# A change to a kernel

A Trainium2 kernel in raw Bass. Each change is traced through the code before it is run; then its result is given, and at the end why.

## The inputs

From the reference program:

~~~python
kernel_name = 'mk_xattn_ffn_d1_seqx_r8_6a6c9f'
~~~

The reference program's inputs, by name, type and shape:

~~~text
x: float32 [16, 256, 128]
ctx_1024: float32 [16, 1601, 128]
mask_BxS2_ik0: int32 [16, 1601]
L0_xattn_Wq: float32 [128, 128]
L0_xattn_bq: float32 [128]
L0_xattn_Wk: float32 [128, 128]
L0_xattn_bk: float32 [128]
L0_xattn_Wv: float32 [128, 128]
L0_xattn_bv: float32 [128]
L0_ffn_norm_scale: float32 [128]
L0_ffn_w_router: float32 [8, 128]
L0_ffn_w_up: float32 [8, 512, 128]
L0_ffn_w_down: float32 [8, 128, 256]
~~~

## The kernel

This version passes the check below. Parts that the changes do not touch are left out, as marked.

~~~python
from contextlib import ExitStack
import concourse.bass as bass
from concourse import mybir
F32 = mybir.dt.float32
F32R = mybir.dt.float32r
I32 = mybir.dt.int32
U32 = mybir.dt.uint32
ALU = mybir.AluOpType
ACT = mybir.ActivationFunctionType
AX = mybir.AxisListType
P = 128
LN_EPS = 1e-5
# ... lines 13 to 16 left out
BANK = 512
def wait(eng, sem, value):
    if not isinstance(value, int) or value > 0:
        eng.wait_ge(sem, value)
def xattn_moe(nc, x, ctx_rows, ctx_cols, mask, wq_t, wk_t, wv, bq, bk, bv, norm_scale, w_router_t,
              w_up_t, w_down_t, out):
    B, SQ, D = x.shape
    SK = ctx_rows.shape[1]
    E, _, H2 = w_up_t.shape
    H = H2 // 2
    QT = SQ // P
    UNITS = B * QT
    SCORE_CHUNKS = 4
    CW = -(-SK // SCORE_CHUNKS)
    CW += CW % 2
    SKE = SCORE_CHUNKS * CW
    TOK = B * SQ
    KT = -(-SK // P)
    TAIL = SK - (KT - 1) * P
    GROUPS = -(-KT // 4)
# ... lines 37 to 39 left out
    PAIRS = B // 2
    RING = 4
    TOP_K = 2
    FIRST_UNITS = UNITS * 3 // 4
# ... lines 44 to 50 left out
    W = D + 2
    KEPT = 8
# ... lines 53 to 67 left out
    x_tiles = x.rearrange("b (p t) d -> b p t d", t=QT)
# ... lines 69 to 74 left out
    with st:
# ... lines 76 to 85 left out
        wv_sb = sb("wv_sb", [P, D])
# ... lines 87 to 96 left out
        ident = sb("ident", [P, P])
# ... lines 98 to 101 left out
        x_in = sb("x_in", [P, 2, QT, D])
# ... lines 103 to 119 left out
        probs_t = attention[:, SKE + 2 * SK:SKE + 2 * SK + KT * P]
# ... lines 121 to 127 left out
        o_t = sb("o_t", [P, 2, P])
# ... lines 129 to 131 left out
        ve2 = sb("ve2", [P, 2])
# ... lines 133 to 139 left out
        xnt = sb("xnt", [P, 2, P])
# ... lines 141 to 143 left out
        sdiff = sb("sdiff", [P, 1])
        e2 = sb("e2", [P, 2, 1])
# ... lines 146 to 149 left out
        kept = sb("kept", [P, KEPT, TOP_K, W])
# ... lines 151 to 155 left out
        before = sb("before", [P, P])
# ... lines 157 to 188 left out
        ps = st.enter_context(nc.psum_tensor("ps", [P, 8, BANK], F32))
        ps_scores = ps[:, 0:SCORE_CHUNKS, 0:CW]
        ps_turn = ps[:, 4:6, :]
        ps_o = ps[:, 6, :]
        ps_misc = ps[:, 7, :]
        RANK = 384
# ... lines 195 to 201 left out
        s_x = [sem(f"x_loaded{j}") for j in range(2)]
# ... lines 203 to 205 left out
        s_ctxt_low = sem("ctxt_low")
# ... lines 207 to 217 left out
        s_xb = sem("x_plus_bv_ready")
# ... lines 219 to 225 left out
        s_scores = sem("scores_ready")
        s_turned = sem("probs_turned")
        s_pv = sem("pv_done")
        s_attn = sem("attn_ready")
# ... lines 230 to 232 left out
        s_rt = sem("rt_ready")
        s_logits = sem("logits_ready")
# ... lines 235 to 240 left out
        s_pt_act = sem("probs_t_by_act")
        s_ot = sem("o_t_ready")
        s_xtc = sem("xt_copied")
        s_wqkc = sem("query_key_product_copied")
        s_rtc = sem("rt_copied")
        s_e2 = sem("e2_ready")
# ... lines 247 to 253 left out
        s_max = sem("max_done")
# ... lines 255 to 257 left out
        s_gtc = sem("gt_split")
# ... lines 259 to 263 left out
        s_st1 = sem("ln1_stats")
        s_mv1 = sem("ln1_moments")
        s_ve1 = sem("ln1_var_eps")
        s_rs1 = sem("ln1_rstd")
        s_xn1 = sem("xn1_ready")
        s_st2 = sem("ln2_stats")
        s_mv2 = sem("ln2_moments")
        s_ve2 = sem("ln2_var_eps")
        s_rs2 = sem("ln2_rstd")
        s_coef = sem("ln2_coefficients_ready")
        s_mm = sem("minus_mean_ready")
        s_xn2 = sem("xn2_ready")
        s_lg = sem("logits_read")
        s_top = sem("top_ready")
        s_sd = sem("sdiff_ready")
# ... lines 279 to 281 left out
        s_gates = sem("gates_ready")
# ... lines 283 to 288 left out
        s_spot = sem("spots_marked")
# ... lines 290 to 294 left out
        def is_unit(u):
            return not isinstance(u, int) or 0 <= u < UNITS
        def is_block(m):
            return not isinstance(m, int) or 0 <= m < NB
        def run(eng, slot, before_steps, step):
            for u in range(UNITS - 1):
                slot(u // 4, u % 4)
            before_steps()
            for m in range(NB + 3):
                step(m)
                if m in LATE_SLOTS:
                    u = UNITS - 1 + LATE_SLOTS.index(m)
                    slot(u // 4, u % 4)
        def sent(eng, m):
            if m >= 0:
# ... lines 310 to 326 stand in the diff
                sp.dma_start(ctx_sb[0:TAIL, j, KT - 1], ctx_rows[b][(KT - 1) * P:SK]).then_inc(s_ctx[j], 16)
            def load_expert(e):
                wait(sp, s_wup_low, e)
                sp.dma_start(wup_in[:].unsqueeze(1), w_up_t[bass.ds(e, 1)].rearrange("e d h -> d e h")).then_inc(s_wup, 16)
                sp.dma_start(wdn_sb[:, bass.ds(e, 1)],
                             w_down_t[bass.ds(e, 1)].rearrange("e (c p) d -> p e c d", p=P)).then_inc(s_wdn, 16)
# ... lines 333 to 338 stand in the diff
                sp.dma_start(dst, src).then_inc(s_consts, 16)
            load(0, 1)
            load_expert(0)
            for b in range(2, B):
# ... lines 343 to 356 left out
            def scattered(units):
                for r in range(KEPT):
                    sp.wait_ge(s_scat[r], 16 * TOP_K * len(range(r, units, KEPT)))
# ... lines 360 to 373 left out
            def load_parts(u, n):
# ... lines 375 to 378 left out
                if u == 0:
                    sp.wait_ge(s_exp, UNITS)
                    sp.wait_ge(s_pv, UNITS)
# ... lines 382 to 389 left out
            for m in range(NB):
# ... lines 391 to 394 left out
                if 0 <= n < FIRST_UNITS // CH:
# ... lines 396 to 398 left out
            for u in range(FIRST_UNITS, UNITS, CH):
                load_parts(u, CH)
            for n in range(STORED_EARLY, UNITS // CH):
                store(n)
            sp.wait_ge(s_stored, 16 * UNITS // CH)
        N_CONSTS = 4 * 16
        @block.gpsimd
        def _(pool):
            def make_xb(i, j):
                b = 2 * i + j
                pool.wait_ge(s_x[j], 16 * (i + 1))
                wait(pool, s_base, QT * (b - 1))
                wait(pool, s_xn2, QT * (b - 1))
                for t in range(QT):
                    last = pool.tensor_tensor(x1[:, 2 * j + t], x_in[:, j, t], bv_rows[:], ALU.add)
                last.then_inc(s_xb, 1)
            def rstd_of_x(i, j):
# ... lines 416 to 430 stand in the diff
                    pool.wait_ge(s_ve2, u)
                    wait(pool, s_xn2, u - 2)
                    wait(pool, s_base, u - 2)
                    pool.tensor_tensor(rstd2[:, j], ve2[:], minus_half[:], ALU.pow).then_inc(s_rs2, 1)
                    pool.wait_ge(s_rs2, u)
# ... lines 436 to 438 left out
            def count_batch(b):
# ... lines 440 to 448 left out
            def name_results(b):
                r = 2 * b % KEPT
                pool.wait_ge(s_xn2, 2 * b + 2)
                pool.iota(kept[:, r:r + 2, :, D].bitcast(I32), pattern=[[TOP_K, 2], [1, TOP_K]], base=2 * b * TOP_K,
                          channel_multiplier=TOP_K * UNITS).then_inc(s_ids, 1)
            def scatter(n):
                u, c = n // TOP_K, n % TOP_K
                b = u // 2
                if n % (2 * TOP_K) == 0:
                    pool.wait_ge(s_place, b + 1)
                    pool.wait_ge(s_ids, b + 1)
                    pool.wait_ge(s_gates, u + 2)
                pool.indirect_dma_start(rows_in, bass.IndirectOffsetOnAxis(ap=place[:, c, u:u + 1], axis=0),
                                        kept[:, u % KEPT, c], None).then_inc(s_scat[u % KEPT], 16)
# ... lines 463 to 465 left out
            pool.memset(ident[:], 0.0).then_inc(s_pool, 1)
# ... lines 467 to 483 left out
            pool.iota(limit_i[:], pattern=[[REGION, E], [P, UNITS]], base=0, channel_multiplier=0).then_inc(s_tables, 1)
# ... lines 485 to 491 left out
            pool.iota(filler[:, :, D].bitcast(I32), pattern=[[P, FILLS]], base=TOP_K * TOK,
# ... lines 493 to 500 left out
            pool.tensor_copy(regions[:], regions_i[:]).then_inc(s_tables, 1)
            pool.wait_ge(s_tables, 14)
            pool.tensor_copy(before_r[:], before[:]).then_inc(s_tables, 1)
# ... lines 504 to 521 stand in the diff
                                        blk_y[:, m % YR], None).then_inc(s_sent[m % XR], 16)
            for u in range(UNITS - 1):
                slot(u)
            for u, m in enumerate(LATE_SLOTS):
                if m < 3:
                    slot(UNITS - 1 + u)
            for m in range(NB):
# ... lines 529 to 537 stand in the diff
                send_result(m)
        @block.scalar
        def _(act):
            act.wait_ge(s_pool, 3)
            act.activation(warm[:], minus_half[:, 0:1], ACT.Exp)
# ... lines 543 to 545 left out
            def prep_xt(i, j):
                b = 2 * i + j
                act.wait_ge(s_xt, b + 1)
                wait(act, s_gt, b)
                act.activation(xt_sb[:], ps_misc[:, 0:SQ], ACT.Copy).then_inc(s_xtc, 1)
            def norm_unit(u):
                act.wait_ge(s_coef, u + 1)
                if u >= KEPT:
                    act.wait_ge(s_scat[u % KEPT], 16 * TOP_K * (u // KEPT))
                act.activation(kept[:, u % KEPT, :, 0:D], x1[:, u % RING:u % RING + 1].broadcast_to([P, TOP_K, D]),
                               ACT.Identity, bias=shift2[:, u % 2, 1:2], scale=rstd2[:, u % 2, 1:2]).then_inc(s_xn2, 1)
            def add_skip(u):
                act.activation(base_all[:, u], x1[:, u % RING], ACT.Identity, bias=shift2[:, u % 2, 0:1],
                               scale=scale2[:, u % 2]).then_inc(s_base, 1)
            def exp_unit(i, k):
                u = 4 * i + k
                act.wait_ge(s_ebias, u + 1)
                wait(act, s_turned, GROUPS * (u - 1))
# ... lines 564 to 602 stand in the diff
                wait(act, s_scores, QT * (b - 1))
                act.activation(ctxt_high[:, j, 0:SK], ctxt_in[:], ACT.Copy).then_inc(s_ctxt_high, 1)
            def split_up_weights(e):
                act.wait_ge(s_wup, 16 * (e + 1))
                if e == 0:
                    act.wait_ge(s_consts, N_CONSTS)
                act.activation(wup_high[:, bass.ds(e, 1)], wup_in[:].unsqueeze(1), ACT.Copy,
                               scale=norm_col[:]).then_inc(s_wup_high, 1)
            prep_xt(0, 0)
            split_ctxt(0, 0)
            exp_unit(0, 0)
            split_ctxt(0, 1)
            def block_xt(m):
                act.wait_ge(s_bxt, m + 1)
                wait(act, s_up, m - 1)
                act.activation(xt_high[:, m % 2], ps[:, 0, 0:P], ACT.Copy).then_inc(s_xt_high, 1)
            def step(m):
# ... lines 620 to 625 left out
                if is_block(m - 2):
                    act.wait_ge(s_ht, m - 1)
                    wait(act, s_down, m - 3)
                    act.activation(hid_t[:, m % 2], ps[:, 4 + m % 2, 0:HC * P], ACT.Copy).then_inc(s_htc, 1)
# ... lines 630 to 637 left out
        def _(dve):
            def take_waits(n):
                dve.memset(spare[:, n:n + 1], 0.0)
            def ln1_stats(i, j):
                dve.wait_ge(s_x[j], 16 * (i + 1))
                for t in range(QT):
                    last = dve.bn_stats(st1[:, t], x_in[:, j, t])
                last.then_inc(s_st1, 1)
            def ln1_moments(i, j):
                dve.wait_ge(s_st1, 2 * i + j + 1)
                take_waits(0)
                for t in range(QT):
                    last = dve.bn_aggr(mv1[:, t], st1[:, t])
                last.then_inc(s_mv1, 1)
            def ln1_var(i, j):
                dve.wait_ge(s_mv1, 2 * i + j + 1)
                dve.tensor_scalar(ve1[:], mv1[:, :, 1], LN_EPS, None, ALU.add).then_inc(s_ve1, 1)
            def ln1_norm(i, j):
                b = 2 * i + j
                dve.wait_ge(s_rs1, b + 1)
                wait(dve, s_xt, b - 1)
                for t in range(QT):
# ... lines 660 to 670 stand in the diff
            def query_bias(i, j):
                b = 2 * i + j
                dve.wait_ge(s_xn1, b + 1)
                wait(dve, s_ebias, QT * (b - 1))
                take_waits(5)
                for t in range(QT):
                    last = dve.tensor_tensor_reduce(out=xn1_wqbk[:, t], in0=xn1[:, j, t], in1=wqbk_rows[:], scale=1.0, scalar=0.0,
                                                    op0=ALU.mult, op1=ALU.add, accum_out=qbk[:, j, t:t + 1])
                last.then_inc(s_qbk, 1)
            def maximum(i, k):
                u = 4 * i + k
                j = k // 2
                dve.wait_ge(s_scores, u + 1)
# ... lines 684 to 686 left out
                dve.tensor_tensor_reduce(out=scores.rearrange("p (c w) -> p c w", c=SCORE_CHUNKS), in0=ps_scores,
                                         in1=mbias[:, j].rearrange("p (c w) -> p c w", c=SCORE_CHUNKS), scale=1.0,
                                         scalar=LOWEST, op0=ALU.add, op1=ALU.max,
                                         accum_out=smax[:, k:k + 1]).then_inc(s_max, 1)
            def bias_sum(i, k):
                u = 4 * i + k
                j = k // 2
                dve.wait_ge(s_max, u + 1)
                dve.wait_ge(s_qbk, 2 * i + j + 1)
                dve.tensor_scalar(smax2[:, k:k + 1], smax[:, k:k + 1], qbk[:, j, k % 2:k % 2 + 1], -SCALE, ALU.add,
                                  ALU.mult).then_inc(s_max2, 1)
            def bias(i, k):
                u = 4 * i + k
                dve.wait_ge(s_max2, u + 1)
                dve.scalar_tensor_tensor(ebias[:, k:k + 1], qbk[:, k // 2, k % 2:k % 2 + 1], SCALE, smax2[:, k:k + 1],
                                         ALU.mult, ALU.add).then_inc(s_ebias, 1)
            def post_sum(i, kk):
                u = 4 * i + kk
                r = kk % RING
                dve.wait_ge(s_exp, u + 1)
                dve.reciprocal(rsum[:, r:r + 1], esum[:, r:r + 1]).then_inc(s_rsum, 1)
            def post(i, kk):
                u = 4 * i + kk
                r = kk % RING
                dve.wait_ge(s_rsum, u + 1)
                dve.wait_ge(s_attn, u + 1)
                dve.wait_ge(s_xb, (2 * i + kk // 2 + 1))
                dve.scalar_tensor_tensor(x1[:, r], ps_o[:, 0:D], rsum[:, r:r + 1], x1[:, r], ALU.mult,
                                         ALU.add).then_inc(s_x1, 1)
            def ln2_stats(i, kk):
                u = 4 * i + kk
                dve.wait_ge(s_x1, u + 1)
                dve.bn_stats(st2[:], x1[:, kk % RING]).then_inc(s_st2, 1)
            def ln2_moments(i, kk):
                dve.wait_ge(s_st2, 4 * i + kk + 1)
                wait(dve, s_mm, 4 * i + kk)
                take_waits(2)
                dve.bn_aggr(mv2[:], st2[:]).then_inc(s_mv2, 1)
# ... lines 725 to 730 stand in the diff
                wait(dve, s_coef, u)
                dve.tensor_scalar(minus_mean[:], mv2[:, 0:1], -1.0, None, ALU.mult).then_inc(s_mm, 1)
            def best(i, kk):
                dve.wait_ge(s_logits, 4 * i + kk + 1)
                take_waits(3)
                dve.max(top[:], ps_misc[:, 0:E]).then_inc(s_top, 1)
            def best_index(i, kk):
                dve.wait_ge(s_top, 4 * i + kk + 1)
                take_waits(4)
                dve.max_index(top_i[:], top[:], ps_misc[:, 0:E]).then_inc(s_lg, 1)
            def best_difference(i, kk):
                wait(dve, s_e2, 4 * i + kk)
                dve.tensor_tensor(sdiff[:], top[:, 1:2], top[:, 0:1], ALU.subtract).then_inc(s_sd, 1)
            def best_number(i, kk):
                dve.wait_ge(s_lg, 4 * i + kk + 1)
                dve.tensor_copy(top_f[:, kk % 2], top_i[:, 0:2]).then_inc(s_topf, 1)
            def unit_gates(i, kk):
                return kept[:, (4 * i + kk) % KEPT, :, D + 1]
            def gates_sum(i, kk):
                dve.wait_ge(s_e2, 4 * i + kk + 1)
                dve.tensor_scalar(den[:], e2[:, kk % 2], 1.0, None, ALU.add).then_inc(s_den, 1)
            def gates_hot(i, kk):
                u = 4 * i + kk
                dve.wait_ge(s_topf, u + 1)
                dve.tensor_tensor(hot[:, :, u], iota_f[:].unsqueeze(1).broadcast_to([P, TOP_K, E]),
                                  top_f[:, kk % 2].unsqueeze(2).broadcast_to([P, TOP_K, E]), ALU.is_equal).then_inc(s_hot, 1)
            def gates_first(i, kk):
                dve.wait_ge(s_den, 4 * i + kk + 1)
                dve.wait_ge(s_xn2, 4 * i + kk + 1)
                dve.reciprocal(unit_gates(i, kk)[:, 0:1], den[:]).then_inc(s_w1, 1)
            def gates_second(i, kk):
                dve.wait_ge(s_w1, 4 * i + kk + 1)
                w = unit_gates(i, kk)
                dve.tensor_tensor(w[:, 1:2], w[:, 0:1], e2[:, kk % 2], ALU.mult).then_inc(s_gates, 1)
            def split_ctxt(i, j):
                b = 2 * i + j
                dve.wait_ge(s_ctxt_high, b + 1)
                wait(dve, s_scores, QT * (b - 1))
                dve.tensor_tensor(ctxt_low[:, j, 0:SK], ctxt_in[:], ctxt_high[:, j, 0:SK].bitcast(F32),
                                  ALU.subtract).then_inc(s_ctxt_low, 1)
            def split_up_weights(e):
                dve.wait_ge(s_wup_high, e + 1)
                dve.scalar_tensor_tensor(wup_low[:, bass.ds(e, 1)], wup_in[:].unsqueeze(1), norm_col[:],
                                         wup_high[:, bass.ds(e, 1)].bitcast(F32), ALU.mult, ALU.subtract).then_inc(s_wup_low, 1)
            def last_probs_t(i, k):
                u = 4 * i + k
                dve.wait_ge(s_turned, GROUPS * (u + 1))
# ... lines 778 to 853 stand in the diff
            def ln1(i, j):
                ln1_stats(i, j)
                ln1_moments(i, j)
                ln1_var(i, j)
                ln1_norm(i, j)
            dve.wait_ge(s_wqk, 1)
            dve.tensor_copy(wqk_sb[:], ps_misc[:, 0:D])
            dve.tensor_copy(wqbk_rows[:], ps_misc[:, D:2 * D + 1])
# ... lines 862 to 868 stand in the diff
            maximum(0, 0)
            bias_sum(0, 0)
            bias(0, 0)
            ln1(0, 1)
# ... lines 873 to 879 left out
            def find_places(b):
                us = slice(2 * b, 2 * b + 2)
                dve.wait_ge(s_rank, b + 1)
                if 2 * b + 2 in (FIRST_UNITS, UNITS):
                    g = 0 if 2 * b + 2 == FIRST_UNITS else 1
                    then(dve.tensor_copy(ends_f[:, g], ps_misc[:, RANK + 2 * E:RANK + 3 * E]))
                spots = ps_misc[:, RANK:RANK + 2 * E].rearrange("p (u e) -> p u e", u=2)
                dve.tensor_tensor(spot_k[:], hot[:, :, us], spots.unsqueeze(1).broadcast_to([P, TOP_K, 2, E]),
                                  ALU.mult).then_inc(s_spot, 1)
                dve.wait_ge(s_spot, b + 1)
# ... lines 890 to 903 left out
            def table_full():
                dve.wait_ge(s_tables, 15)
                then(reach(0, ends_f[:, 0], FIRST_UNITS, 1, ALU.is_ge))
                then(reach(1, ends_f[:, 0], FIRST_UNITS, 0, ALU.is_gt))
                dve.tensor_copy(starts[:, E:SEGMENTS].rearrange("p (a e) -> p a e", e=E), reached[:, 0:2])
                dve.tensor_tensor(segments[:, E:2 * E], reached[:, 1], reached[:, 0], ALU.subtract)
                then(dve.tensor_copy(segments[:, 0:E], reached[:, 0]))
                order_segments(E)
# ... lines 912 to 942 left out
            def sum_choices(n):
                if n == 0:
                    dve.wait_ge(s_base, UNITS)
# ... lines 946 to 953 left out
            def step(m):
# ... lines 955 to 964 left out
                if m == LAST_RANK + 1:
                    find_places(B - 1)
# ... lines 967 to 975 left out
            run(dve, slot, lambda: split_block(0), step)
            for n in range(SUMMED_EARLY, 2 * (UNITS // CH)):
                (sum_choices, add_base)[n % 2](n // 2)
        @block.tensor
        def _(pe):
# ... lines 981 to 990 stand in the diff
                last.then_inc(s_xt, 1)
            def prep_gt(i, j):
# ... lines 993 to 1010 stand in the diff
                    pe.wait_ge(s_exp, u + 1)
                if g < 2:
                    wait(pe, *((s_pt_act, 3 * u) if g == 0 else (s_pt_dve, u)))
                else:
                    pe.wait_ge(s_pt_act, 3 * u + g - 1)
                for t in range(4 * g, min(4 * g + 4, KT)):
                    n = batch_part(t)
                    last = pe.transpose(ps_turn[0:n, g % 2, (t - 4 * g) * P:(t - 4 * g + 1) * P],
                                        probs[:, k % 2, t * P:t * P + n], ident[:])
                last.then_inc(s_turned, 1)
            def times_ctx(i, k, g):
# ... lines 1022 to 1026 left out
                if g < GROUPS - 1:
                    pe.wait_ge(s_pt_act, 3 * u + g + 1)
                else:
                    pe.wait_ge(s_pt_dve, u + 1)
                for t in range(4 * g, min(4 * g + 4, KT)):
                    n = batch_part(t)
                    last = pe.matmul(ps_o[:, 0:P], ctx_sb[0:n, j, t], probs_t[0:n, t * P:(t + 1) * P],
                                     start=t == 0, stop=t == KT - 1)
                if g == GROUPS - 1:
                    last.then_inc(s_pv, 1)
# ... lines 1037 to 1087 stand in the diff
                at = 2 * b
                if b == 0:
                    pe.wait_ge(s_tables, 15)
                pe.wait_ge(s_seen, 2 * b + 2)
                pe.wait_ge(s_lg, min(2 * b + 4, UNITS))
                spots = ps_misc[:, RANK:RANK + 2 * E]
                pe.matmul(spots, before_r[:], both[:, 2 * b:2 * b + 2].rearrange("p u e -> p (u e)"), start=True, stop=False)
                last = pe.matmul(spots, ones_r[:], seen[:, at:at + 2].rearrange("p u e -> p (u e)"), start=False, stop=True)
                if 2 * b + 2 in (FIRST_UNITS, UNITS):
                    last = pe.matmul(ps_misc[:, RANK + 2 * E:RANK + 3 * E], ones_r[:], seen[:, at + 2], start=True, stop=True)
                last.then_inc(s_rank, 1)
            def turn_block(m):
                pe.wait_ge(s_blk[m % XR], 16 * (m // XR + 1))
                wait(pe, s_xt_low, m)
                pe.transpose(ps[:, 0, 0:P], blk_x[:, m % XR, 0:D], ident[:]).then_inc(s_bxt, 1)
# ... lines 1103 to 1109 left out
            def step(m):
# ... lines 1111 to 1114 left out
                if is_block(m):
# ... lines 1116 to 1119 left out
                    for n, (rows, weights) in enumerate(products):
                        last = pe.matmul(ps[:, 2 + m % 2], rows[:, m % 2],
                                         weights[:, bass.ds(e, 1)].rearrange("p a h -> p (a h)"), start=n == 0,
                                         stop=n == len(products) - 1)
                    last.then_inc(s_up, 1)
                    if m % CH == CH - 1 and is_block(m + 1):
                        load_owners(m + 1)
                if is_block(m - 2):
# ... lines 1128 to 1132 left out
                    for c in range(HC):
                        last = pe.transpose(ps[:, 4 + m % 2, c * P:(c + 1) * P], hid[:, m % 2, c * P:(c + 1) * P], ident[:])
                    last.then_inc(s_ht, 1)
                if is_block(m - 3):
# ... lines 1137 to 1141 left out
                    for c in range(HC):
                        last = pe.matmul(ps[:, (1, 6)[m % 2], 0:D], hid_t[:, (m - 3) % 2, c * P:(c + 1) * P],
# ... lines 1144 to 1185 left out
~~~

## The check

Each version is built for the chip and then run in the instruction-level simulator with its race detector on. The run must end, and the outputs must be finite and agree with the reference within bounds. A version can fail by a data race, a semaphore race, a deadlock, NaN or inf, wrong values, a read of memory that it has not written, or a refusal by the build. The simulator fills memory that was never written with NaN and refuses most reads of bytes that still belong to an earlier tile.

## Change 1, to the kernel above

~~~diff
--- before.py
+++ after.py
@@ -310,17 +310,20 @@
                 eng.wait_ge(s_sent[m % XR], 16 * (m // XR + 1))
         @block.sync
         def _(sp):
+            def load_x(b):
+                wait(sp, s_xn1, b - 1)
+                wait(sp, s_xb, b - 1)
+                sp.dma_start(x_in[:, b % 2], x_tiles[b]).then_inc(s_x[b % 2], 16)
             def load(i, j):
                 b = 2 * i + j
-                wait(sp, s_xn1, b - 1)
-                wait(sp, s_xb, b - 1)
-                sp.dma_start(x_in[:, j], x_tiles[b]).then_inc(s_x[j], 16)
                 wait(sp, s_ctxt_low, b)
                 sp.dma_start(ctxt_in[:], ctx_cols[b]).then_inc(s_ctxt, 16)
                 if isinstance(i, int) and b == 0:
                     sp.wait_ge(s_mstore, 16)
                 wait(sp, s_max, QT * (b - 1))
                 sp.dma_start(mbias[:, j, 0:SK], mbias_dram[b].partition_broadcast(P)).then_inc(s_mbias[j], 16)
+                if b + 1 < B:
+                    load_x(b + 1)
                 wait(sp, s_pv, QT * (b - 1))
                 sp.dma_start(ctx_sb[:, j, 0:KT - 1],
                              ctx_rows[b][0:(KT - 1) * P].rearrange("(t p) d -> p t d", p=P)).then_inc(s_ctx[j], 16)
@@ -333,6 +336,7 @@
             sp.dma_start(mask_i, mask).then_inc(s_mask, 16)
             for dst, src in ((wqt_sb[:], wq_t), (wkt_sb[:], wk_t), (bq_col[:], bq), (bk_col[:], bk)):
                 sp.dma_start(dst, src).then_inc(s_consts_qk, 16)
+            load_x(0)
             load(0, 0)
             for dst, src in ((wv_sb[:], wv), (wr_in[:], w_router_t), (bv_rows[:], bv.partition_broadcast(P)),
                              (norm_col[:], norm_scale)):
@@ -416,15 +420,7 @@
                 pool.wait_ge(s_ve1, 2 * i + j + 1)
                 wait(pool, s_xn1, 2 * i + j)
                 pool.tensor_tensor(rstd1[:], ve1[:], minus_half[:], ALU.pow).then_inc(s_rs1, 1)
-            def slot_first(i, k):
-                u = 4 * i + k
-                if k % 2 == 1 and is_unit(u + 3):
-                    rstd_of_x(i + 1, k // 2)
-                if k == 3 and is_unit(u + 1):
-                    make_xb(i + 1, 0)
-                if k == 1 and is_unit(u):
-                    make_xb(i, 1)
-            def slot_second(i, k):
+            def coefficients(i, k):
                 u = 4 * i + k
                 if is_unit(u - 1):
                     j = (k - 1) % 2
@@ -504,18 +500,24 @@
             pool.wait_ge(s_consts, N_CONSTS)
             make_xb(0, 0)
             def slot(u):
-                slot_first(u // 4, u % 4)
-                b = (u - 6) // 2
-                turn = range(4 * b + 2 * (u % 2), 4 * b + 2 * (u % 2) + 2) if u >= 6 else ()
-                if turn:
-                    scatter(turn[0])
-                slot_second(u // 4, u % 4)
-                if turn:
-                    scatter(turn[1])
-                if u % 2 == 0 and 4 <= u:
-                    count_batch((u - 4) // 2)
-                if u % 2 == 1 and 5 <= u:
-                    name_results((u - 5) // 2)
+                b = u // 2
+                coefficients(u // 4, u % 4)
+                if u % 2 == 0:
+                    if b >= 3:
+                        scatter(4 * (b - 3))
+                    if b >= 2:
+                        count_batch(b - 2)
+                        name_results(b - 2)
+                    if b >= 3 and u != 2 * B + 2:
+                        scatter(4 * (b - 3) + 1)
+                else:
+                    if b + 2 < B:
+                        rstd_of_x((b + 2) // 2, b % 2)
+                    if b + 1 < B:
+                        make_xb((b + 1) // 2, (b + 1) % 2)
+                    if b >= 3:
+                        scatter(4 * (b - 3) + 2)
+                        scatter(4 * (b - 3) + 3)
             def send_result(m):
                 pool.wait_ge(s_y2, m + 1)
                 pool.indirect_dma_start(parts, bass.IndirectOffsetOnAxis(ap=blk_x[:, m % XR, D:D + 1].bitcast(I32), axis=0),
@@ -529,9 +531,8 @@
                 if m + 3 in LATE_SLOTS:
                     slot(UNITS - 1 + LATE_SLOTS.index(m + 3))
                 if m + 2 == LATE_SLOTS[3]:
-                    name_results(B - 1)
-                    for n in range(2):
-                        scatter(TOP_K * (UNITS - 3) + n)
+                    for n in range(TOP_K + 1):
+                        scatter(TOP_K * (UNITS - 4) + 1 + n)
                 if m == LAST_RANK:
                     for n in range(2 * TOP_K):
                         scatter(TOP_K * (UNITS - 2) + n)
@@ -564,39 +565,67 @@
                 wait(act, s_rsum, u - 3)
                 act.activation(probs[:, k % 2], scores[:, 0:SK], ACT.Exp, bias=ebias[:, k:k + 1], scale=SCALE,
                                accum_out=esum[:, k:k + 1]).then_inc(s_exp, 1)
-            def slot(i, k):
-                u = 4 * i + k
-                nxt = (i, k // 2 + 1) if k < 2 else (i + 1, 0)
-                prep = k % 2 == 0 and is_unit(u + 2)
+            def copy_turned_row(u):
+                act.wait_ge(s_rt, u + 1)
+                wait(act, s_logits, u - 1)
+                act.activation(xnt[:, u % 2], ps_misc[:, 0:P], ACT.Copy).then_inc(s_rtc, 1)
+            def copy_probs_t(u, g):
+                act.wait_ge(s_turned, GROUPS * u + g + 1)
+                if g == 0:
+                    wait(act, s_pv, u)
+                act.activation(probs_t[:, g * BANK:(g + 1) * BANK], ps_turn[:, g % 2], ACT.Copy).then_inc(s_pt_act, 1)
+            def copy_o(u):
+                act.wait_ge(s_pv, u + 1)
+                wait(act, s_attn, u - 1)
+                act.activation(o_t[:, u % 2], ps_o[:, 0:P], ACT.Copy).then_inc(s_ot, 1)
+            def second_gate(u):
+                act.wait_ge(s_sd, u + 1)
+                wait(act, s_gates, u - 1)
+                act.activation(e2[:, u % 2], sdiff[:], ACT.Exp).then_inc(s_e2, 1)
+            def even_slot(i, k):
+                u = 4 * i + k
+                if is_unit(u + 2):
+                    prep_xt(*((i, 1) if k == 0 else (i + 1, 0)))
+                if is_unit(u):
+                    copy_probs_t(u, 0)
+                    copy_probs_t(u, 1)
                 if is_unit(u - 2):
                     norm_unit(u - 2)
-                if k % 2 == 1 and is_unit(u + 3):
+                    copy_turned_row(u - 2)
+                if is_unit(u):
+                    copy_probs_t(u, 2)
+                if is_unit(u - 2):
+                    add_skip(u - 2)
+                if k == 2 and is_unit(u):
+                    split_up_weights(i)
+                if is_unit(u + 1):
+                    exp_unit(i, k + 1)
+                if is_unit(u):
+                    copy_o(u)
+                if is_unit(u - 2):
+                    second_gate(u - 2)
+            def odd_slot(i, k):
+                u = 4 * i + k
+                if is_unit(u - 2):
+                    norm_unit(u - 2)
+                    copy_turned_row(u - 2)
+                if is_unit(u):
+                    copy_probs_t(u, 0)
+                if is_unit(u - 2):
+                    add_skip(u - 2)
+                if is_unit(u):
+                    copy_probs_t(u, 1)
+                    copy_probs_t(u, 2)
+                if is_unit(u + 3):
                     split_ctxt(i + 1, k // 2)
-                if is_unit(u - 2):
-                    act.wait_ge(s_rt, u - 1)
-                    wait(act, s_logits, u - 3)
-                    act.activation(xnt[:, k % 2], ps_misc[:, 0:P], ACT.Copy).then_inc(s_rtc, 1)
-                    add_skip(u - 2)
-                wait(act, s_pv, min(u, UNITS) if isinstance(u, int) else u)
-                for g in range(GROUPS - 1):
-                    if is_unit(u):
-                        act.wait_ge(s_turned, GROUPS * u + g + 1)
-                        act.activation(probs_t[:, g * BANK:(g + 1) * BANK], ps_turn[:, g % 2],
-                                       ACT.Copy).then_inc(s_pt_act, 1)
-                    if prep and g == 0:
-                        prep_xt(*nxt)
                 if is_unit(u + 1):
                     exp_unit(*((i, k + 1) if k < 3 else (i + 1, 0)))
                 if is_unit(u):
-                    act.wait_ge(s_pv, u + 1)
-                    wait(act, s_attn, u - 1)
-                    act.activation(o_t[:, k % 2], ps_o[:, 0:P], ACT.Copy).then_inc(s_ot, 1)
-                if is_unit(u - 2):
-                    act.wait_ge(s_sd, u - 1)
-                    wait(act, s_gates, u - 3)
-                    act.activation(e2[:, (k - 2) % 2], sdiff[:], ACT.Exp).then_inc(s_e2, 1)
-                if k == 1 and is_unit(u):
-                    split_up_weights(i)
+                    copy_o(u)
+                if is_unit(u - 2):
+                    second_gate(u - 2)
+            def slot(i, k):
+                (even_slot, odd_slot)[k % 2](i, k)
             def split_ctxt(i, j):
                 b = 2 * i + j
                 act.wait_ge(s_ctxt, 16 * (b + 1))
@@ -660,11 +689,13 @@
                     last = dve.tensor_scalar(xn1[:, j, t, 0:D], x_in[:, j, t], mv1[:, t, 0:1], rstd1[:, t:t + 1],
                                              ALU.subtract, ALU.mult)
                 last.then_inc(s_xn1, 1)
-            def prep_gt(i, j):
+            def gt_first(i, j):
                 b = 2 * i + j
                 dve.wait_ge(s_gt, b + 1)
                 wait(dve, s_scores, QT * (b - 1))
                 dve.tensor_scalar(gt_high[:, j], ps_misc[:, 0:SQ], side_sb[:, 0:1], None, ALU.add).then_inc(s_gth, 1)
+            def gt_second(i, j):
+                b = 2 * i + j
                 dve.wait_ge(s_gth, b + 1)
                 dve.scalar_tensor_tensor(gt_low[:, j], ps_misc[:, 0:SQ], side_sb[:, 0:1], gt_high[:, j].bitcast(F32),
                                          ALU.add, ALU.subtract).then_inc(s_gtc, 1)
@@ -725,6 +756,7 @@
             def ln2_var(i, kk):
                 u = 4 * i + kk
                 dve.wait_ge(s_mv2, u + 1)
+                wait(dve, s_rs2, u)
                 if u == 0:
                     dve.wait_ge(s_moment_consts, 4)
                 dve.scalar_tensor_tensor(ve2[:], ve_mul[:], mv2[:, 1:2], ve_add[:], ALU.mult, ALU.add).then_inc(s_ve2, 1)
@@ -778,76 +810,102 @@
                 wait(dve, s_pv, u)
                 dve.tensor_copy(probs_t[0:TAIL, (KT - 1) * P:KT * P],
                                 ps_turn[0:TAIL, (GROUPS - 1) % 2, 0:P]).then_inc(s_pt_dve, 1)
-            def slot(i, k):
-                u = 4 * i + k
-                nxt = (i, k // 2 + 1) if k < 2 else (i + 1, 0)
-                following = (i, k + 1) if k < 3 else (i + 1, 0)
-                prep = k % 2 == 0 and is_unit(u + 2)
-                ln1 = k % 2 == 1 and is_unit(u + 3)
-                ahead = (i + 1, k // 2)
+            def even_slot(i, k):
+                u = 4 * i + k
+                prep = is_unit(u + 2)
+                nxt = (i, 1) if k == 0 else (i + 1, 0)
                 if prep:
                     split_ctxt(*nxt)
-                if k == (3 if i < PAIRS - 1 else 2) and is_unit(u):
-                    split_up_weights(i)
-                if not prep and is_unit(u - 3):
+                if is_unit(u - 1):
+                    post_sum(i, k - 1)
+                    post(i, k - 1)
+                    ln2_stats(i, k - 1)
+                if prep:
+                    gt_first(*nxt)
+                if is_unit(u - 1):
+                    ln2_moments(i, k - 1)
+                if prep:
+                    gt_second(*nxt)
+                if is_unit(u - 1):
+                    ln2_var(i, k - 1)
+                if is_unit(u + 1):
+                    maximum(i, k + 1)
+                    bias_sum(i, k + 1)
+                if is_unit(u - 3):
                     gates_sum(i, k - 3)
-                if ln1:
-                    ln1_stats(*ahead)
-                if not prep and is_unit(u - 3):
+                if is_unit(u + 1):
+                    bias(i, k + 1)
+                if is_unit(u):
+                    last_probs_t(i, k)
+                if is_unit(u - 2):
+                    best(i, k - 2)
+                if is_unit(u - 3):
                     gates_hot(i, k - 3)
                     gates_first(i, k - 3)
+                if is_unit(u - 2):
+                    best_index(i, k - 2)
+                if is_unit(u + 4):
+                    ln1_stats(i + 1, k // 2)
+                if is_unit(u - 3):
                     gates_second(i, k - 3)
-                if ln1:
-                    ln1_moments(*ahead)
+                if is_unit(u - 2):
+                    best_difference(i, k - 2)
+                    best_number(i, k - 2)
+                if is_unit(u + 4):
+                    ln1_moments(i + 1, k // 2)
+                if u == UNITS - 2:
+                    split_up_weights(i)
+                if u == FIRST_UNITS + 4:
+                    table_full()
+            def odd_slot(i, k):
+                u = 4 * i + k
+                following = (i, k + 1) if k < 3 else (i + 1, 0)
                 if is_unit(u - 1):
                     post_sum(i, k - 1)
-                if ln1:
-                    ln1_var(*ahead)
+                if is_unit(u + 1):
+                    query_bias(*((i, 1) if k == 1 else (i + 1, 0)))
                 if is_unit(u - 1):
                     post(i, k - 1)
-                if is_unit(u - 2):
-                    best(i, k - 2)
-                    best_index(i, k - 2)
+                if is_unit(u - 3):
+                    gates_sum(i, k - 3)
+                if is_unit(u - 1):
+                    ln2_stats(i, k - 1)
+                if is_unit(u - 3):
+                    gates_hot(i, k - 3)
+                if is_unit(u - 1):
+                    ln2_moments(i, k - 1)
+                if is_unit(u - 3):
+                    gates_first(i, k - 3)
+                if is_unit(u - 1):
+                    ln2_var(i, k - 1)
                 if is_unit(u + 1):
                     maximum(*following)
-                if is_unit(u + 1):
                     bias_sum(*following)
+                if is_unit(u - 3):
+                    gates_second(i, k - 3)
                 if is_unit(u + 1):
                     bias(*following)
                 if is_unit(u - 2):
+                    best(i, k - 2)
+                if is_unit(u + 3):
+                    ln1_var(i + 1, k // 2)
+                if is_unit(u - 2):
+                    best_index(i, k - 2)
+                if is_unit(u):
+                    last_probs_t(i, k)
+                if is_unit(u - 2):
                     best_difference(i, k - 2)
-                if is_unit(u - 1):
-                    ln2_stats(i, k - 1)
-                if prep and is_unit(u - 3):
-                    gates_sum(i, k - 3)
-                if is_unit(u - 1):
-                    ln2_moments(i, k - 1)
-                if prep and is_unit(u - 3):
-                    gates_hot(i, k - 3)
-                if is_unit(u) and not prep:
-                    last_probs_t(i, k)
-                if is_unit(u - 1):
-                    ln2_var(i, k - 1)
-                if prep and is_unit(u - 3):
-                    gates_first(i, k - 3)
-                if prep and is_unit(u - 3):
-                    gates_second(i, k - 3)
-                if is_unit(u - 2):
                     best_number(i, k - 2)
-                if ln1:
-                    ln1_norm(*ahead)
-                if prep:
-                    prep_gt(*nxt)
-                if is_unit(u) and prep:
-                    last_probs_t(i, k)
-                if prep:
-                    query_bias(*nxt)
-                if u % 2 == 1 and u >= 5:
+                if k == 3 and is_unit(u + 1):
+                    split_up_weights(i)
+                if is_unit(u + 3):
+                    ln1_norm(i + 1, k // 2)
+                if u >= 5:
                     find_places((u - 5) // 2)
-                if u == FIRST_UNITS + 4:
-                    table_full()
                 if u == FIRST_UNITS + 5:
                     table_rows(0, FULL, E)
+            def slot(i, k):
+                (even_slot, odd_slot)[k % 2](i, k)
             dve.wait_ge(s_mask, 16)
             dve.tensor_scalar(mbias_rows, mask_i, 0, MASKED, ALU.is_equal, ALU.mult).then_inc(s_mrows, 1)
             dve.wait_ge(s_iota, 1)
@@ -862,7 +920,8 @@
             dve.tensor_copy(side_sb[:], ps_misc[:, 2 * D + 1:2 * D + 2]).then_inc(s_wqkc, 1)
             ln1(0, 0)
             dve.wait_ge(s_pad, 3)
-            prep_gt(0, 0)
+            gt_first(0, 0)
+            gt_second(0, 0)
             dve.wait_ge(s_ones1, 1)
             query_bias(0, 0)
             split_ctxt(0, 0)
@@ -981,10 +1040,11 @@
             pe.wait_ge(s_consts_qk, N_CONSTS)
             pe.wait_ge(s_pad, 3)
             pe.wait_ge(s_ident, 1)
-            def prep_xt(i, j, routed):
+            def prep_xt(i, j):
                 b = 2 * i + j
                 pe.wait_ge(s_xn1, b + 1)
-                wait(pe, s_lg, routed)
+                wait(pe, s_lg, 2 * b - 4)
+                wait(pe, s_spot, b - 3)
                 wait(pe, s_gtc, b)
                 for t in range(QT):
                     last = pe.transpose(ps_misc[:, t * P:(t + 1) * P], xn1[:, j, t, 0:D], ident[:])
@@ -993,18 +1053,20 @@
                 b = 2 * i + j
                 pe.wait_ge(s_xtc, b + 1)
                 pe.matmul(ps_misc[:, 0:SQ], wqk_sb[:], xt_sb[:], start=True, stop=True).then_inc(s_gt, 1)
-            def score(i, k):
+            def score(i, k, chunks):
                 u = 4 * i + k
                 j = k // 2
-                pe.wait_ge(s_gtc, 2 * i + j + 1)
-                pe.wait_ge(s_ctxt_low, 2 * i + j + 1)
-                wait(pe, s_max, u)
-                for c in range(SCORE_CHUNKS):
+                if 0 in chunks:
+                    pe.wait_ge(s_gtc, 2 * i + j + 1)
+                    pe.wait_ge(s_ctxt_low, 2 * i + j + 1)
+                    wait(pe, s_max, u)
+                for c in chunks:
                     products = ((gt_high, ctxt_high), (gt_high, ctxt_low), (gt_low, ctxt_high))
                     for m, (queries, keys) in enumerate(products):
                         last = pe.matmul(ps_scores[:, c], queries[:, j, (k % 2) * P:(k % 2 + 1) * P],
                                          keys[:, j, c * CW:(c + 1) * CW], start=m == 0, stop=m == len(products) - 1)
-                last.then_inc(s_scores, 1)
+                if SCORE_CHUNKS - 1 in chunks:
+                    last.then_inc(s_scores, 1)
             def turn(i, k, g):
                 u = 4 * i + k
                 if g == 0:
@@ -1037,51 +1099,86 @@
             def route(i, kk):
                 pe.wait_ge(s_rtc, 4 * i + kk + 1)
                 pe.matmul(ps_misc[:, 0:E], xnt[:, kk % 2], wr_sb[:], start=True, stop=True).then_inc(s_logits, 1)
-            def slot(i, k):
-                u = 4 * i + k
-                nxt = (i, k // 2 + 1) if k < 2 else (i + 1, 0)
-                prep = k % 2 == 0 and is_unit(u + 2)
+            def turn_row(u):
+                pe.wait_ge(s_xn2, u + 1)
+                wait(pe, s_lg, u)
+                if u % 2 == 0:
+                    if is_unit(u + 4):
+                        pe.wait_ge(s_gtc, u // 2 + 3)
+                    wait(pe, s_spot, u // 2 - 1)
+                pe.transpose(ps_misc[:, 0:P], kept[:, u % KEPT, 0, 0:D], ident[:]).then_inc(s_rt, 1)
+            def attend(u):
+                pe.wait_ge(s_ot, u + 1)
+                pe.matmul(ps_o[:, 0:D], o_t[:, u % 2], wv_sb[:], start=True, stop=True).then_inc(s_attn, 1)
+            def even_slot(i, k):
+                u = 4 * i + k
+                nxt = (i, 1) if k == 0 else (i + 1, 0)
+                first, second = range(SCORE_CHUNKS // 2), range(SCORE_CHUNKS // 2, SCORE_CHUNKS)
                 if is_unit(u + 1):
-                    score(*((i, k + 1) if k < 3 else (i + 1, 0)))
+                    score(i, k + 1, first)
+                if is_unit(u + 2):
+                    prep_xt(*nxt)
+                if is_unit(u - 1):
+                    attend(u - 1)
                 if is_unit(u):
                     turn(i, k, 0)
-                if is_unit(u - 2):
-                    pe.wait_ge(s_xn2, u - 1)
-                    wait(pe, s_lg, u - 2)
-                    if k % 2 == 0:
-                        wait(pe, s_spot, (u - 4) // 2)
-                    if k % 2 == 1 and is_unit(u + 1):
-                        pe.wait_ge(s_gtc, (2 * i + k // 2 + 2))
-                    pe.transpose(ps_misc[:, 0:P], kept[:, (u - 2) % KEPT, 0, 0:D], ident[:]).then_inc(s_rt, 1)
+                if is_unit(u + 2):
+                    prep_gt(*nxt)
+                if is_unit(u):
+                    turn(i, k, 1)
+                if is_unit(u + 1):
+                    score(i, k + 1, second)
+                if is_unit(u):
+                    turn(i, k, 2)
+                if is_unit(u - 2):
+                    turn_row(u - 2)
+                if is_unit(u):
+                    turn(i, k, 3)
+                    times_ctx(i, k, 0)
+                    times_ctx(i, k, 1)
+                if is_unit(u - 2):
+                    route(i, k - 2)
+                if is_unit(u):
+                    times_ctx(i, k, 2)
+                    times_ctx(i, k, 3)
+            def odd_slot(i, k):
+                u = 4 * i + k
+                following = (i, k + 1) if k < 3 else (i + 1, 0)
+                first, second = range(SCORE_CHUNKS // 2), range(SCORE_CHUNKS // 2, SCORE_CHUNKS)
+                if is_unit(u + 1):
+                    score(*following, first)
                 if is_unit(u - 1):
-                    pe.wait_ge(s_ot, u)
-                    pe.matmul(ps_o[:, 0:D], o_t[:, (k - 1) % 2], wv_sb[:], start=True, stop=True).then_inc(s_attn, 1)
+                    attend(u - 1)
+                if is_unit(u):
+                    turn(i, k, 0)
+                if is_unit(u - 2):
+                    turn_row(u - 2)
+                if is_unit(u + 1):
+                    score(*following, second)
                 if is_unit(u):
                     turn(i, k, 1)
+                    turn(i, k, 2)
                 if is_unit(u - 2):
                     route(i, k - 2)
-                if prep:
-                    prep_xt(*nxt, u - 1)
                 if is_unit(u):
                     times_ctx(i, k, 0)
-                    turn(i, k, 2)
                     turn(i, k, 3)
                     times_ctx(i, k, 1)
-                if u % 2 == 1 and u >= 5:
+                    times_ctx(i, k, 2)
+                if u >= 5:
                     rank_batch((u - 5) // 2)
-                if prep:
-                    prep_gt(*nxt)
-                if is_unit(u):
-                    times_ctx(i, k, 2)
+                if is_unit(u):
                     times_ctx(i, k, 3)
+            def slot(i, k):
+                (even_slot, odd_slot)[k % 2](i, k)
             pe.matmul(ps_misc[:, 0:D], wqt_sb[:], wkt_sb[:], start=True, stop=True)
             pe.matmul(ps_misc[:, D:2 * D], bk_col[:].broadcast_to([P, P]), wqt_sb[:], start=True, stop=True)
             pe.matmul(ps_misc[:, 2 * D:2 * D + 1], bq_col[:].broadcast_to([P, P]), bk_col[:], start=True, stop=True)
             pe.matmul(ps_misc[:, 2 * D + 1:2 * D + 2], wkt_sb[:], bq_col[:], start=True, stop=True).then_inc(s_wqk, 1)
             pe.wait_ge(s_wqkc, 1)
-            prep_xt(0, 0, 0)
+            prep_xt(0, 0)
             prep_gt(0, 0)
-            score(0, 0)
+            score(0, 0, range(SCORE_CHUNKS))
             pe.wait_ge(s_consts, N_CONSTS)
             pe.wait_ge(s_wr, 1)
             def rank_batch(b):
~~~

### Trace

1. Hunks in order.
- SP: `load_x(b)` split out of `load`; x of b+1 is issued after mbias of b (`x_in`, `s_x`, `s_xn1`, `s_xb`).
- Pool: `slot_first`/`slot_second` become `coefficients` plus a parity-split `slot`; scatter, name and count order changes, as do the tail scatters.
- ACT: `slot` is split into `even_slot`/`odd_slot`; `norm_unit`, the row copy, the `probs_t` copies and `exp_unit` are reordered; `split_up_weights` moves to k == 2.
- DVE: `prep_gt` is split in two, `ln2_var` gains a wait on `s_rs2`, and `query_bias` moves to the odd slot.
- PE: `prep_xt` takes waits on `s_lg` and `s_spot`; `score` is split by chunks; `turn_row` and `attend` are named; the order changes. Banks 0-3 scores, 4-5 turn, 6 `ps_o`, 7 `ps_misc`.

2. `load_x(b+1)` overwrites the half of batch b-1. It waits `s_xn1` >= b and `s_xb` >= b, so both readers of b-1 are done; `ln1_stats` precedes `ln1_norm` on DVE. Could SP hang? In `load(0,1)`, `load_x(2)` needs `s_xb` 1, from `make_xb(0,0)`, which needs `N_CONSTS`. Those four DMAs are issued before `load(0,1)`. `s_xn1` 1 comes from `ln1(0,0)` in the preamble. `ln1(0,1)` needs x of 1, issued inside `load(0,0)` behind the wait on `s_mstore`. In the middle, `load(b+1)` issues x of b+2 after `s_xb` b+1 (Pool slot 2b-1), `s_max` 2b (slot 2b-2) and `s_ctxt_low` b+1 (slot 2b-2); `ln1_stats` of b+2 is at slot 2b. No cycle. The placement of `load_expert(e)` in the b loop is left out.

3. Pool counts. Even slot u = 2b scatters n = 4(b-3) and +1; odd slots scatter +2 and +3. Slot 6 gives 0,1; slot 7 gives 2,3. Last slot 2B+2 has b = B+1: n = 4(B-2) only, the +1 skipped. The tail gives `TOP_K * (UNITS - 4) + 1 + n`, that is 4B-7, 4B-6, 4B-5, then 4B-4 to 4B-1 at `LAST_RANK`. Every n occurs once. `name_results(b-2)` reaches B-1 in slot 2B+2, so the removed tail call is covered.

4. Pool waits. Slot 2b `scatter(4(b-3))` needs `s_place` b-2 (`find_places(b-3)` in DVE slot 2b-1), `s_ids` b-2 (Pool slot 2b-2) and `s_gates` 2b-4 (DVE slot 2b-2). `name_results(b-2)` needs `s_xn2` 2b-2, which ACT slot 2b-1 gives; `norm_unit` has itself waited for the old scatter of that kept slot. `rstd_of_x` takes batch 2 at slot 1, 3 at slot 3, as before; `make_xb` takes 1 at slot 1, 2 at slot 3. `make_xb(b+1)` in slot u = 2b+1 needs `s_base` u-1, from `add_skip(u-2)` in ACT slot u. Closed.

5. Bank 7, even slot u = 2b, batch b+1. `prep_xt` waits `s_lg` >= u-2 (`best_index(u-3)` read the last logits), `s_spot` >= b-2 (`find_places(b-3)`, slot u-1) and `s_gtc` >= b+1. At slot 4: `s_lg` 2, the two units routed. `prep_gt` waits `s_xtc`. `turn_row(u-2)` waits `s_gtc` u'/2+3 = b+2, after both gt reads, and `s_spot` b-2, `s_lg` u-2. `route` waits `s_rtc`. In odd slots `turn_row` waits `s_lg` u-2. `rank_batch` waits `s_lg` u-1, the logits of this slot. Can the last rank overtake `find_places(B-2)`, with no `turn_row` in slot 2B+2? It waits `s_seen` 2B. What `count_batch` waits for is left out, but seen rows need `hot` of the last unit, which DVE writes in slot 2B+2, after `find_places(B-2)` in slot 2B+1.

6. Banks 0-3. First chunks wait `s_max` u; the second half follows on the same queue; the increment is in the half with chunk 3. Each bank keeps its own start and stop, and the Trainium skill limits an accumulation group's clearing to its bank, so interleaved transposes in banks 4, 5 and 7 do not disturb it.

7. Banks 4-5. Turn 0 waits `s_pt_act` 3u, turn 1 `s_pt_dve` u, turn 2 3u+1, turn 3 3u+2. ACT copies 0, 1, 2 in order with `s_turned` 4u+1, +2, +3. Bank 6: `attend(u-1)` waits `s_ot` u; the wait of `times_ctx` g == 0 is left out and unchanged, still after `attend` on PE.

8. Deadlock in an even slot. PE: score first, xt, attend, turn 0, gt, turn 1, score second, turn 2, turn_row, turn 3, ctx 0-1, route, ctx 2-3. ACT: xt copy, copies 0 and 1, norm, row copy, copy 2, skip, exp, o, gate. `turn_row` needs norm(u-2), which needs `s_coef` u-1 from Pool slot u-1 and turn 1 behind it; met. ACT's row copy needs `s_rt`, and PE's turn 2 before it needs copy 0 only; met. DVE: post(u-1) needs `attend`; `gt_first` needs `prep_gt`; `maximum(u+1)` needs the second score half; `bias(u+1)` precedes `last_probs_t`, so ACT's exp is released. `best(u-2)` needs `route`, which needs turn 3 but not `s_pt_dve` u+1. Met.

9. Odd slot. ACT norm and row copy come first; PE `turn_row` follows turn 0, then turn 2 waits ACT copy 0, issued after the row copy. Met. DVE `ln1_norm` needs `s_rs1`: Pool does `coefficients` (needs `ln2_var(u-1)`, earlier on DVE) then `rstd_of_x` (needs `ln1_var`, earlier). `query_bias` of b+1 precedes `bias_sum(u+1)` and `ln1_norm` of b+2, whose `xn1` half held batch b. Is `s_rs2` >= u in `ln2_var(u)` circular? It counts unit u-1, Pool slot u, while DVE is in slot u+1. Met.

10. Vector read-after-write: the skill says the pipeline drain does not make this safe without a semaphore. `best_difference` reads `top` after `best_index` waited `s_top`; `gt_second` waits `s_gth`; `gates_second` waits `s_w1`; `bias` waits `s_max2`. `table_full` at even slot FIRST_UNITS+4 follows `find_places` at FIRST_UNITS+3.

11. Up weights: ACT at k == 2, DVE at k == 3 or slot UNITS-2, after ACT's half. `split_up_weights` on DVE late in slot 4e-1 delays SP's next expert; ctxt of 2e+2 is needed only at ACT slot 4e+1. Negative indices: kk = -1 gives r = 3 and xb count 2i, right.

12. Nothing found fails. The riskiest access is `prep_xt` writing bank 7 against `find_places`, closed by `wait(pe, s_spot, b - 3)` with `wait(pe, s_lg, 2 * b - 4)`. The residue of risk is in left-out waits. The forecast is a pass.

Verdict before the run: it passes the check (chance of passing: 82 in 100).

### Result

The version passed the check. It also gave the right result on a Trainium2 chip.

## Why change 1 passed

A near version failed with a data race:

~~~text
RaceCondition: Single-core race (core 0)
WRITE(ve2) without proper synchronization with prior op READ(ve2) which is Pool instruction #46, but this WRITE is only synchronized with Pool instructions through #45.
Prior Instruction I-1002 :  PL TensorTensor wait:S[ln2_var_eps]>=2 out=[dt.float32@rstd2_set+2:[[4, 128], [1, 2]]] in=[dt.float32@ve2_set:[[2, 128], [1, 2]], dt.float32@minus_half_set:[[2, 128], [1, 2]]] op=AluOpType.pow  update:S[ln2_rstd]++1
[cut]
~~~

From that version to this one:

~~~diff
--- before.py
+++ after.py
@@ -757,4 +757,5 @@
                 u = 4 * i + kk
                 dve.wait_ge(s_mv2, u + 1)
+                wait(dve, s_rs2, u)
                 if u == 0:
                     dve.wait_ge(s_moment_consts, 4)
~~~

`ve2` is a single buffer. `ln2_var` of unit u writes it on DVE, and Pool's `pow` for unit u-1 reads it. The wait `wait(dve, s_coef, u)` comes only after that write, so without the new line the preceding `ln2_var` covers Pool's reads just through unit u-2.

In slot u the old DVE order called `best(i, k - 2)` before `ln2_var(i, k - 1)`, which writes `ve2` for unit u-1. `best` there waits for the logits of unit u-2. Those need `route`, the row copy, `norm_unit` and `s_coef`, and so the `pow` of that unit. The new even and odd slots call `best` after `ln2_var`, which removes that cover. In `ln2_var` of unit u, `wait(dve, s_rs2, u)` restores it by demanding u finished `pow` results, those of units 0 to u-1.

The near version lacks this line only. Its message shows a read of `ve2` in I-1002, which waits `S[ln2_var_eps]>=2` and so is unit 1's `pow`. The racing write, likely unit 2's, is ordered only through Pool instruction #45, one before the reader #46. The rule, that a write must be ordered after another engine's last read of the same bytes, comes from the message. Pool does `pow` of unit u-1 in its slot u and DVE writes unit u in slot u+1, so the wait closes no cycle.

The trace in hindsight. The forecast was right. The closest to deciding is step 9, "Is `s_rs2` >= u in `ln2_var(u)` circular?": its answer is correct, but it tests only for a hang and never says that the write of `ve2` against Pool's read is what the wait protects. Step 12 names `prep_xt` on bank 7 as the riskiest access instead. The close of step 5 on the last rank rests partly on the left-out lines of `count_batch`, and steps 2 and 7 mark left-out lines of their own. The pass settles these doubts for this version.

To carry over. When a reordering moves a call that waits (here `best`) behind a write to a single-buffered tile, check which earlier cross-engine read that wait was silently covering, and that a new wait counts the read of the immediately preceding unit.
